# A change to a kernel

A Trainium2 kernel in Tile for eight cores. Each change is traced through the code before it is run; then its result is given, and at the end why.

## The inputs

From the reference program:

~~~python
kernel_name = 'mk_prb_d1_jaxref_r8_5b882e'
~~~

The reference program's inputs, by name, type and shape, before any split over the cores:

~~~text
L0_attn_x: bfloat16 [16, 256, 128]
L0_attn_Wq: bfloat16 [128, 128]
L0_attn_bq: bfloat16 [128]
L0_attn_Wk: bfloat16 [128, 128]
L0_attn_bk: bfloat16 [128]
L0_attn_Wv: bfloat16 [128, 128]
L0_attn_bv: bfloat16 [128]
L0_attn_Wo: bfloat16 [128, 128]
L0_attn_bo: bfloat16 [128]
L0_attn_phase_modulators: bfloat16 [16, 16]
L0_attn_interference_weights: bfloat16 [16]
L0_ffn_gate_w: bfloat16 [8, 128]
L0_ffn_w1: bfloat16 [8, 128, 512]
L0_ffn_b1: bfloat16 [8, 512]
L0_ffn_w2: bfloat16 [8, 512, 128]
L0_ffn_b2: bfloat16 [8, 128]
~~~

## The kernel

This version passes the check below.

~~~python
import itertools
import numpy as np
import concourse.bass as bass
import concourse.tile as tile
from concourse import mybir
from concourse.masks import make_identity
DT = mybir.dt
ALU = mybir.AluOpType
ACT = mybir.ActivationFunctionType
AX = mybir.AxisListType
BF, F32, I32, I16 = DT.bfloat16, DT.float32, DT.int32, DT.int16
ALL = ("core_a", "core_b", "hbm")
NB, SEQ, EMB = 16, 256, 128
NT = NB * SEQ // 128
WL, HD, HPC = 16, 8, 2
NE, DFF, CAP = 8, 512, 640
CB = 8
CT = CB * 2
PIECES = ((0, 0, 2), (0, 2, 8), (1, 0, 8), (0, 8, 16), (1, 8, 14), (1, 14, 16))
SENDS = {3: (0, 8), 4: (8, 14), 5: (14, 16)}
SCALE = 1.0 / float(np.sqrt(HD))
SMAX = 72.0
KERR = 2.7e-18 * 1000000.0
SIDE = {
    (0, 0): "L4 A4 A8 A12", (0, 1): "P0", (0, 2): "Q0", (0, 6): "B4", (0, 7): "X4 B8", (0, 8): "C4 X8", (0, 9): "D4 C8 B12",
    (0, 10): "D8 X12", (0, 11): "C12", (0, 12): "D12",
    (1, 0): "P4 L16", (1, 1): "Q4 P8 M16", (1, 2): "Q8 P12 A16", (1, 3): "Q12 B16 A20", (1, 4): "X16", (1, 5): "C16 B20 A24",
    (1, 6): "D16 X20", (1, 7): "C20 B24 A28", (1, 8): "D20 X24", (1, 9): "C24 B28", (1, 10): "D24 X28", (1, 11): "C28",
    (1, 12): "D28",
    (2, 1): "P16", (2, 2): "Q16 P20", (2, 3): "Q20 P24", (2, 4): "Q24 P28", (2, 5): "Q28",
}
NS = 4
SHIFT = [round(128 * j / NS) for j in range(NS)]
WEIGHT = [round(256 * 2.0 ** (-a / 128)) / 256 for a in SHIFT]
LATE = 2
MOE = (1, 0)
AHEAD = 1000.0
POOL_AHEAD = 3000.0
MARGIN = 2500.0
class Paced:
    def __init__(self, eng, cost):
        self.eng, self.cost, self.t = eng, cost, 0.0
    def __getattr__(self, name):
        call = getattr(self.eng, name)
        def issue(**kw):
            self.t += self.cost(name, kw)
            return call(**kw)
        return issue
def _fast(ap):
    return ap is None or (ap.dtype in (BF, I16) and "PSUM" not in str(ap.space))
def vector_cost(name, kw):
    n = kw["out"].free_size() if "out" in kw else 0
    if name == "bn_stats":
        return 202.0
    if name == "reciprocal":
        return 65.0 + 6.25 * n
    ptr = 60.0 if any(not isinstance(kw.get(z), (int, float, type(None))) for z in ("scalar1", "scalar2", "scalar")) else 0.0
    if name == "tensor_copy":
        return 65.0 + (0.53 if kw["in_"].dtype in (BF, I16) else 1.04) * n
    if name == "tensor_scalar":
        return 65.0 + ptr + (0.294 if _fast(kw["in0"]) else 1.04) * n
    if name == "tensor_tensor":
        return 65.0 + (0.555 if _fast(kw["in0"]) and _fast(kw["in1"]) else 1.04) * n
    return 65.0 + ptr + 1.04 * n
def pool_cost(name, kw):
    n = kw["out"].free_size() if "out" in kw else 64
    if name == "tensor_scalar":
        return (90.0 + 0.93 * n) if n > 200 else 420.0
    if name == "tensor_tensor":
        return 60.0 + 1.95 * n
    return 100.0 + n
def input_shard_spec():
    return {
        "L0_attn_Wq": (None, ALL),
        "L0_attn_Wk": (None, ALL),
        "L0_attn_Wv": (None, ALL),
        "L0_attn_bq": (ALL,),
        "L0_attn_bk": (ALL,),
        "L0_attn_phase_modulators": (None, ALL),
    }
def kernel(tc, ins, outs):
    nc = tc.nc
    ins = {k: v[tuple(slice(None) for _ in v.shape)] for k, v in ins.items()}
    V, G = Paced(nc.vector, vector_cost), Paced(nc.gpsimd, pool_cost)
    S, PE = nc.scalar, nc.tensor
    x = ins["L0_attn_x"]
    out = outs[0][:, :, :]
    groups = [list(range(8))]
    with (
        tc.sbuf_pool(name="const", bufs=1) as cp,
        tc.sbuf_pool(name="work", bufs=2) as wp,
        tc.sbuf_pool(name="epool", bufs=4) as ep,
        tc.sbuf_pool(name="spool", bufs=3) as sp,
        tc.sbuf_pool(name="eoff", bufs=2) as eo,
        tc.sbuf_pool(name="xw", bufs=2) as xw,
        tc.psum_pool(name="ps_s", bufs=2) as ps_s,
        tc.psum_pool(name="ps_pv", bufs=2) as ps_pv,
        tc.psum_pool(name="ps_a", bufs=1) as ps_a,
        tc.psum_pool(name="ps_m", bufs=3) as ps_m,
    ):
        xs = cp.tile([128, NT, EMB], BF, name="xs")
        xv = x.rearrange("b (t p) e -> p (b t) e", p=128)
        wqk = cp.tile([128, 128], BF, name="wqk")
        bqk = cp.tile([128, 1], BF, name="bqk")
        wv = cp.tile([128, HPC * HD], BF, name="wv")
        pm = cp.tile([128, WL, HPC], BF, name="pm")
        iwb = cp.tile([128, WL], BF, name="iwb")
        wst = cp.tile([128, 2, HPC * HD], BF, name="wst")
        xo = cp.tile([128, 4, EMB], BF, name="xo")
        gw = cp.tile([NE, EMB], BF, name="gw")
        b1r = cp.tile([32, 128], BF, name="b1r")
        b2r = cp.tile([NE, EMB], BF, name="b2r")
        bvc = cp.tile([128, 1], BF, name="bvc")
        bor = cp.tile([1, EMB], BF, name="bor")
        wo = cp.tile([128, EMB], BF, name="wo")
        w1s = cp.tile([128, NE, DFF], BF, name="w1s")
        w2s = cp.tile([128, NE, 4, EMB], BF, name="w2s")
        ident = cp.tile([128, 128], BF, name="ident")
        v9 = cp.tile([128, NS, NT, HPC, HD + 1], BF, name="v9")
        hsel = cp.tile([64, HPC], BF, name="hsel")
        cnt = cp.tile([128, NE], F32, name="cnt")
        big = cp.tile([128, 1], F32, name="big")
        flag = cp.tile([1, 1], I32, name="flag")
        nf = WL * HPC
        warm = cp.tile([1, 1], F32, name="warm")
        pmf = cp.tile([128, nf], F32, name="pmf")
        ki = cp.tile([128, nf], I32, name="ki")
        kf = cp.tile([128, nf], F32, name="kf")
        k2 = cp.tile([128, nf], F32, name="k2")
        sn = cp.tile([128, nf], F32, name="sn")
        scl = cp.tile([128, nf], F32, name="scl")
        scb = cp.tile([128, nf], F32, name="scb")
        iw16 = cp.tile([128, WL], F32, name="iw16")
        def rest_of_loads():
            for a, b in ((4, 10), (10, 16), (16, 24), (24, 32)):
                nc.sync.dma_start(out=xs[:, a:b, :], in_=xv[:, a:b, :])
            nc.sync.dma_start(out=gw[:], in_=ins["L0_ffn_gate_w"])
            nc.sync.dma_start(out=b1r[:], in_=ins["L0_ffn_b1"].rearrange("e (j f) -> (e j) f", f=128))
            nc.sync.dma_start(out=b2r[:], in_=ins["L0_ffn_b2"])
            nc.sync.dma_start(out=bvc[:], in_=ins["L0_attn_bv"].unsqueeze(1))
            nc.sync.dma_start(out=bor[:], in_=ins["L0_attn_bo"].unsqueeze(0))
            nc.sync.dma_start(out=wo[:], in_=ins["L0_attn_Wo"])
            nc.sync.dma_start(out=w1s[:], in_=ins["L0_ffn_w1"].rearrange("e d f -> d e f"))
            for e in range(NE):
                nc.sync.dma_start(out=w2s[:, e], in_=ins["L0_ffn_w2"][e].rearrange("(j p) d -> p j d", p=128))
        def constants():
            nc.sync.dma_start(out=xs[:, 0:4, :], in_=xv[:, 0:4, :])
            nc.scalar.dma_start(out=pm[:], in_=ins["L0_attn_phase_modulators"].unsqueeze(0).broadcast_to([128, WL, HPC]))
            for j, nm in enumerate(("L0_attn_Wq", "L0_attn_Wk")):
                nc.sync.dma_start(out=wst[:, j], in_=ins[nm])
            nc.vector.memset(warm[:], 0.0)
            S.activation(out=warm[:], in_=warm[:], func=ACT.Sin)
            nc.vector.memset(bqk[:], 0.0)
            for j, nm in enumerate(("L0_attn_bq", "L0_attn_bk")):
                for h in range(HPC):
                    nc.sync.dma_start(out=bqk[64 * j + 32 * h : 64 * j + 32 * h + HD, :],
                                      in_=ins[nm][h * HD : (h + 1) * HD].unsqueeze(1))
            nc.sync.dma_start(out=wv[:], in_=ins["L0_attn_Wv"])
            nc.sync.dma_start(out=iwb[:], in_=ins["L0_attn_interference_weights"].unsqueeze(0).broadcast_to([128, WL]))
            nc.gpsimd.memset(wqk[:], 0.0)
            make_identity(nc, ident[:])
            G.tensor_copy(out=pmf[:].rearrange("p (h w) -> p w h", h=HPC), in_=pm[:])
            G.tensor_scalar(out=ki[:], in0=pmf[:], scalar1=float(1 / np.pi), scalar2=None, op0=ALU.mult)
            G.tensor_copy(out=kf[:], in_=ki[:])
            for c in (3.140625, float(np.pi - 3.140625)):
                G.tensor_scalar(out=k2[:], in0=kf[:], scalar1=c, scalar2=None, op0=ALU.mult)
                G.tensor_tensor(out=pmf[:], in0=pmf[:], in1=k2[:], op=ALU.subtract)
            S.activation(out=sn[:], in_=pmf[:], func=ACT.Sin)
            S.activation(out=warm[:], in_=warm[:], func=ACT.Exp)
            for j in range(2):
                G.tensor_copy(out=wqk[:, 64 * j : 64 * j + 64].rearrange("p (h c) -> p h c", h=2)[:, :, 0:HD],
                              in_=wst[:, j].rearrange("p (h d) -> p h d", h=HPC))
            G.tensor_tensor(out=sn[:], in0=sn[:], in1=sn[:], op=ALU.mult)
            G.tensor_scalar(out=scl[:], in0=sn[:], scalar1=-SCALE, scalar2=SCALE, op0=ALU.mult, op1=ALU.add)
            G.tensor_scalar(out=scb[:], in0=scl[:], scalar1=float(128.0 / np.log(2.0)), scalar2=None, op0=ALU.mult)
            nc.gpsimd.memset(v9[:, 0], 1.0)
            nc.gpsimd.memset(hsel[:], 0.0)
            for h in range(HPC):
                nc.gpsimd.memset(hsel[32 * h : 32 * h + 32, h : h + 1], 1.0)
            G.tensor_scalar(out=iw16[:], in0=iwb[:], scalar1=1.0 / WL, scalar2=None, op0=ALU.mult)
        def ln_stats(src, n, tag):
            st = wp.tile([128, n, 6], F32, name="st" + tag)
            for t in range(n):
                V.bn_stats(out=st[:, t, :], in_=src[:, t, :])
            yield
            sm = wp.tile([128, n], F32, name="sm" + tag)
            V.tensor_tensor(out=sm[:], in0=st[:, :, 1], in1=st[:, :, 4], op=ALU.add)
            df = wp.tile([128, n], F32, name="df" + tag)
            V.tensor_tensor(out=df[:], in0=st[:, :, 1], in1=st[:, :, 4], op=ALU.subtract)
            vs = wp.tile([128, n], F32, name="vs" + tag)
            V.tensor_tensor(out=vs[:], in0=st[:, :, 2], in1=st[:, :, 5], op=ALU.add)
            V.tensor_tensor(out=df[:], in0=df[:], in1=df[:], op=ALU.mult)
            V.scalar_tensor_tensor(out=vs[:], in0=df[:], scalar=32.0, in1=vs[:], op0=ALU.mult, op1=ALU.add)
            V.tensor_scalar(out=vs[:], in0=vs[:], scalar1=1.0 / 128, scalar2=1e-5, op0=ALU.mult, op1=ALU.add)
            yi = wp.tile([128, n], I32, name="yi" + tag)
            V.tensor_scalar(out=yi[:], in0=vs[:].bitcast(I32), scalar1=1, scalar2=None, op0=ALU.arith_shift_right)
            V.tensor_scalar(out=yi[:], in0=yi[:], scalar1=-1.0, scalar2=float(0x5F3759DF), op0=ALU.mult, op1=ALU.add)
            rs = wp.tile([128, n], F32, name="rs" + tag)
            y = yi[:].bitcast(F32)
            for it in range(3):
                t = wp.tile([128, n], F32, name="nt" + tag)
                V.scalar_tensor_tensor(out=t[:], in0=y, scalar=-0.5, in1=y, op0=ALU.mult, op1=ALU.mult)
                V.tensor_tensor(out=t[:], in0=t[:], in1=vs[:], op=ALU.mult)
                V.scalar_tensor_tensor(out=rs[:], in0=t[:], scalar=1.5, in1=y, op0=ALU.add, op1=ALU.mult)
                y = rs[:]
            nm = wp.tile([128, n], F32, name="nm" + tag)
            V.scalar_tensor_tensor(out=nm[:], in0=sm[:], scalar=-0.5, in1=rs[:], op0=ALU.mult, op1=ALU.mult)
            yield sm, rs, nm
        traced = set()
        qT = cp.tile([64, NT * 128], BF, name="qT")
        kT = cp.tile([64, NT * 128], BF, name="kT")
        ssb = {}
        traced = set()
        st = {}
        def scores(g, h):
            st["ps", g] = []
            for b in (g // 2, g // 2 + 1):
                ps = ps_s.tile([128, 2, SEQ], F32, name="ps")
                for kt in range(2):
                    PE.matmul(ps[:, kt], lhsT=kT[32 * h : 32 * h + HD, (2 * b + kt) * 128 : (2 * b + kt + 1) * 128],
                              rhs=qT[32 * h : 32 * h + HD, b * SEQ : (b + 1) * SEQ], start=True, stop=True)
                st["ps", g].append(ps)
        def scores_out(g, h, first=False):
            for b, ps in zip((g // 2, g // 2 + 1), st["ps", g]):
                key = (h, b // CB)
                if key not in ssb:
                    ssb[key] = sp.tile([128, CB, 2, SEQ], F32, name="s")
                if first:
                    V.tensor_copy(out=ssb[key][:, b % CB, 0], in_=ps[:, 0])
                    S.copy(out=ssb[key][:, b % CB, 1], in_=ps[:, 1])
                else:
                    V.tensor_copy(out=ssb[key][:, b % CB], in_=ps[:])
                traced.add((h, b))
        def stage(kind, g, first=False):
            if kind == "L":
                n = {0: 4, 4: 12, 16: 16}[g]
                it = ln_stats(xs[:, g : g + n, :], n, f"_{g}")
                st["ln"] = it if g == 16 else list(it)[-1]
                st["g0"] = g
                if g == 16:
                    next(it)
            elif kind == "M":
                st["ln"] = list(st["ln"])[-1]
            elif kind == "A":
                _, rs, nm = st["ln"]
                xn = st["xn", g] = wp.tile([128, 4, EMB], BF, name="xn")
                for t in range(4):
                    i = g - st["g0"] + t
                    if first and t % 2:
                        S.activation(out=xn[:, t, :], in_=xs[:, g + t, :], func=ACT.Identity, scale=rs[:, i : i + 1],
                                     bias=nm[:, i : i + 1])
                    else:
                        (V if first else G).tensor_scalar(out=xn[:, t, :], in0=xs[:, g + t, :], scalar1=rs[:, i : i + 1],
                                                          scalar2=nm[:, i : i + 1], op0=ALU.mult, op1=ALU.add)
            elif kind == "B":
                pt = st["pt", g] = ps_m.tile([128, 512], BF, name="mm")
                for t in range(4):
                    PE.transpose(pt[:, 128 * t : 128 * t + 128], st["xn", g][:, t, :], ident[:])
            elif kind == "X":
                xnT = st["xnT", g] = wp.tile([128, 512], BF, name="xnT")
                V.tensor_copy(out=xnT[:], in_=st["pt", g][:])
                pq = st["pq", g] = ps_m.tile([128, 512], F32, name="mm")
                PE.matmul(pq[:], lhsT=wqk[:], rhs=xnT[:], start=True, stop=True)
            elif kind == "C":
                pq = st["pq", g]
                for o in ((0, 256), (256, 512)) if first else ((0, 512),):
                    cols = slice(g * 128 + o[0], g * 128 + o[1])
                    V.tensor_scalar(out=qT[:, cols], in0=pq[0:64, o[0] : o[1]], scalar1=bqk[0:64, :], scalar2=None, op0=ALU.add)
                    if first:
                        S.activation(out=kT[:, cols], in_=pq[64:128, o[0] : o[1]], func=ACT.Identity, bias=bqk[64:128, :])
                    else:
                        V.tensor_scalar(out=kT[:, cols], in0=pq[64:128, :], scalar1=bqk[64:128, :], scalar2=None, op0=ALU.add)
                scores(g, 0)
                pvv = st["pvv", g] = ps_m.tile([128, 4, HPC, HD], F32, name="mm")
                for t in range(4):
                    PE.matmul(pvv[:, t], lhsT=st["xnT", g][:, t * 128 : (t + 1) * 128], rhs=wv[:], start=True, stop=True)
            elif kind == "D":
                scores_out(g, 0, first)
                V.tensor_copy(out=v9[:, 0, g : g + 4, :, 0:HD], in_=st["pvv", g][:])
                if g % 16 == 12:
                    for j in range(1, NS):
                        G.tensor_scalar(out=v9[:, j, g - 12 : g + 4], in0=v9[:, 0, g - 12 : g + 4], scalar1=WEIGHT[j],
                                        scalar2=0.0, op0=ALU.mult, op1=ALU.add)
            elif kind == "P":
                scores(g, 1)
            elif kind == "Q":
                scores_out(g, 1)
        nrm = cp.tile([128, NT, 2, HPC], F32, name="nrm")
        def norms(g):
            cols = slice(g * 128, g * 128 + 512)
            sq = cp.tile([64, 2, 512], BF, name="sq")
            V.tensor_tensor(out=sq[:, 0], in0=qT[:, cols], in1=qT[:, cols], op=ALU.mult)
            V.tensor_tensor(out=sq[:, 1], in0=kT[:, cols], in1=kT[:, cols], op=ALU.mult)
            yield
            pn = ps_m.tile([128, 4, 2, HPC], F32, name="mm")
            for t in range(4):
                for j in range(2):
                    PE.matmul(pn[:, t, j], lhsT=sq[:, j, 128 * t : 128 * t + 128], rhs=hsel[:], start=True, stop=True)
            yield
            V.tensor_copy(out=nrm[:, g : g + 4], in_=pn[:])
        def check_range():
            nb16 = cp.tile([128, NT * 2 * HPC], BF, name="nb16")
            V.tensor_scalar(out=nb16[:], in0=nrm[:].rearrange("p t j h -> p (t j h)"), scalar1=1.01, scalar2=None, op0=ALU.mult)
            yield
            pn = ps_m.tile([128, 128], BF, name="mm")
            PE.transpose(pn[:], nb16[:], ident[:])
            yield
            nmx = cp.tile([128, 1], BF, name="nmx")
            V.tensor_reduce(out=nmx[:], in_=pn[:], axis=AX.X, op=ALU.max)
            yield
            pr1 = ps_m.tile([1, 128], BF, name="mm")
            PE.transpose(pr1[:], nmx[:], ident[:])
            yield
            bm = cp.tile([1, NB, 2, HPC], F32, name="bm")
            pv4 = pr1[:].rearrange("p (b t j) -> p b t j", b=NB, t=2)
            row = cp.tile([1, NB, 2, 2 * HPC], F32, name="nrow")
            V.tensor_copy(out=row[:], in_=pv4)
            V.tensor_tensor(out=bm[:].rearrange("p b j h -> p b (j h)"), in0=row[:, :, 0], in1=row[:, :, 1], op=ALU.max)
            bp = cp.tile([1, NB, HPC], F32, name="bp")
            V.tensor_tensor(out=bp[:], in0=bm[:, :, 0], in1=bm[:, :, 1], op=ALU.mult)
            ok = cp.tile([1, NB, HPC], F32, name="okr")
            V.tensor_scalar(out=ok[:], in0=bp[:], scalar1=(SMAX / SCALE) ** 2, scalar2=None, op0=ALU.is_le)
            okm = cp.tile([1, 1], F32, name="okm")
            V.tensor_reduce(out=okm[:], in_=ok[:].rearrange("p b h -> p (b h)"), axis=AX.X, op=ALU.min)
            nc.vector.memset(big[:], 0.0)
            V.tensor_scalar(out=big[0:1, :], in0=okm[:], scalar1=-1.0, scalar2=1.0, op0=ALU.mult, op1=ALU.add)
        base = cp.tile([128, 4, EMB], BF, name="base")
        base_all = cp.tile([128, 8, 4, EMB], BF, name="base_all")
        def moe():
            onesb = cp.tile([128, 128], BF, name="onesb")
            nc.gpsimd.memset(onesb[:], 1.0)
            tri = cp.tile([128, 128], BF, name="tri")
            nc.gpsimd.memset(tri[:], 1.0)
            nc.gpsimd.affine_select(out=tri[:], in_=tri[:], compare_op=ALU.is_ge, fill=0.0, base=0,
                            pattern=[[1, 128]], channel_multiplier=-1)
            lt = cp.tile([128, 8, 8], F32, name="lt")
            nc.gpsimd.memset(lt[:], 1.0)
            nc.gpsimd.affine_select(out=lt[:], in_=lt[:], compare_op=ALU.is_gt, fill=0.0, base=0,
                            pattern=[[1, 8], [-1, 8]], channel_multiplier=0)
            sel = cp.tile([128, 8], F32, name="sel")
            G.tensor_copy(out=sel[:].unsqueeze(1), in_=lt[:, bass.ds(pid, 1), :])
            ewt = cp.tile([128, NE], F32, name="ewt")
            nc.gpsimd.iota(ewt[:], pattern=[[-1, NE]], base=NE, channel_multiplier=0, allow_small_or_imprecise_dtypes=True)
            siw = cp.tile([128, 1], F32, name="siw")
            V.tensor_reduce(out=siw[:], in_=iw16[:], axis=AX.X, op=ALU.add)
            sm, rs, nm = list(ln_stats(xo[:], 4, "_o"))[-1]
            xno = wp.tile([128, 4, EMB], BF, name="xn")
            for t in range(4):
                G.tensor_scalar(out=xno[:, t, :], in0=xo[:, t, :], scalar1=rs[:, t : t + 1],
                                scalar2=nm[:, t : t + 1], op0=ALU.mult, op1=ALU.add)
            yield
            pg = ps_m.tile([128, 512], BF, name="mm")
            PE.transpose(pg[:, 0:NE], gw[:], ident[0:NE, 0:NE])
            PE.transpose(pg[:, 128:160], b1r[:], ident[0:32, 0:32])
            gT = cp.tile([128, NE], BF, name="gT")
            V.tensor_copy(out=gT[:], in_=pg[:, 0:NE])
            b1s = cp.tile([128, 32], F32, name="b1s")
            V.tensor_copy(out=b1s[:], in_=pg[:, 128:160])
            pt = ps_m.tile([128, 512], BF, name="mm")
            for t in range(4):
                PE.transpose(pt[:, 128 * t : 128 * t + 128], xo[:, t, :], ident[:])
            xoT = wp.tile([128, 512], BF, name="xnT")
            V.tensor_copy(out=xoT[:], in_=pt[:])
            pt2 = ps_m.tile([128, 512], BF, name="mm")
            for t in range(4):
                PE.transpose(pt2[:, 128 * t : 128 * t + 128], xno[:, t, :], ident[:])
            xnoT = wp.tile([128, 512], BF, name="xnT")
            V.tensor_copy(out=xnoT[:], in_=pt2[:])
            yield
            pl = ps_m.tile([128, 5, NE], F32, name="mm")
            for t in range(4):
                PE.matmul(pl[:, t], lhsT=xoT[:, 128 * t : 128 * t + 128], rhs=gT[:], start=True, stop=True)
            PE.matmul(pl[:, 4], lhsT=onesb[:], rhs=gT[:], start=True, stop=True)
            gs = cp.tile([128, NE], F32, name="gs")
            V.tensor_scalar(out=gs[:], in0=pl[:, 4], scalar1=-0.5, scalar2=None, op0=ALU.mult)
            lgt = cp.tile([128, 4, NE], F32, name="lgt")
            for t in range(4):
                V.scalar_tensor_tensor(out=lgt[:, t], in0=gs[:], scalar=sm[:, t : t + 1], in1=pl[:, t], op0=ALU.mult, op1=ALU.add)
            V.tensor_tensor(out=lgt[:], in0=lgt[:], in1=rs[:].unsqueeze(2).broadcast_to([128, 4, NE]), op=ALU.mult)
            mx = cp.tile([128, 4], F32, name="mx")
            V.tensor_reduce(out=mx[:], in_=lgt[:], axis=AX.X, op=ALU.max)
            V.tensor_tensor(out=lgt[:], in0=lgt[:], in1=mx[:].unsqueeze(2).broadcast_to([128, 4, NE]), op=ALU.subtract)
            mk = cp.tile([128, 4, NE], F32, name="mk")
            V.scalar_tensor_tensor(out=mk[:], in0=lgt[:], scalar=0.0, in1=ewt[:].unsqueeze(1).broadcast_to([128, 4, NE]),
                                   op0=ALU.is_equal, op1=ALU.mult)
            fm = cp.tile([128, 4], F32, name="fm")
            V.tensor_reduce(out=fm[:], in_=mk[:], axis=AX.X, op=ALU.max)
            mkb = cp.tile([128, 4, NE], BF, name="mkb")
            V.tensor_tensor(out=mkb[:], in0=mk[:], in1=fm[:].unsqueeze(2).broadcast_to([128, 4, NE]), op=ALU.is_equal)
            for _ in range(3):
                yield
            ex = cp.tile([128, 4, NE], F32, name="ex")
            S.activation(out=ex[:], in_=lgt[:], func=ACT.Exp)
            zz = cp.tile([128, 4], F32, name="zz")
            V.tensor_reduce(out=zz[:], in_=ex[:], axis=AX.X, op=ALU.add)
            pr = cp.tile([128, 4], F32, name="pr")
            V.reciprocal(out=pr[:], in_=zz[:])
            yield
            pc = ps_m.tile([128, 5, NE], F32, name="mm")
            for t in range(4):
                PE.matmul(pc[:, 4], lhsT=onesb[:], rhs=mkb[:, t], start=(t == 0), stop=(t == 3))
            for t in range(4):
                for t2 in range(t + 1):
                    PE.matmul(pc[:, t], lhsT=(tri if t2 == t else onesb)[:], rhs=mkb[:, t2], start=(t2 == 0), stop=(t2 == t))
            V.tensor_copy(out=cnt[:], in_=pc[:, 4])
            rk = cp.tile([128, 4, NE], F32, name="rk")
            V.tensor_copy(out=rk[:], in_=pc[:, 0:4])
            cnt_all = cp.tile([128, 8, NE], F32, name="cnt_all")
            with tc.collective(replica_groups=groups, shared_outs=[cnt_all[:]], sems=1) as cc:
                inc = cc.remote_dma_broadcast_einops(cnt_all[:], cnt[:], remote_sem=cc.sems[0], repeat="R p f -> S p R f")
                cc.wait_inc(cc.sems[0], inc, acquire=[cnt_all[:]])
            yield
            off = cp.tile([128, 8, NE], F32, name="off")
            for _ in range(3):
                yield
            V.tensor_tensor(out=off[:], in0=cnt_all[:], in1=sel[:].unsqueeze(2).broadcast_to([128, 8, NE]), op=ALU.mult)
            offs = cp.tile([128, NE], F32, name="offs")
            V.tensor_reduce(out=offs[:], in_=off[:].rearrange("p r e -> p e r"), axis=AX.X, op=ALU.add)
            V.tensor_tensor(out=rk[:], in0=rk[:], in1=offs[:].unsqueeze(1).broadcast_to([128, 4, NE]), op=ALU.add)
            gate = cp.tile([128, 4, NE], F32, name="gate")
            V.scalar_tensor_tensor(out=gate[:], in0=rk[:], scalar=CAP + 0.5, in1=mkb[:], op0=ALU.is_lt, op1=ALU.mult)
            V.tensor_tensor(out=gate[:], in0=gate[:], in1=pr[:].unsqueeze(2).broadcast_to([128, 4, NE]), op=ALU.mult)
            gateb = cp.tile([128, 4, NE], BF, name="gateb")
            V.tensor_copy(out=gateb[:], in_=gate[:])
            pgt = ps_m.tile([NE, 512], BF, name="mm")
            for t in range(4):
                PE.transpose(pgt[:, 128 * t : 128 * t + 128], gateb[:, t], ident[:])
            bvr = cp.tile([128, 128], BF, name="bvr")
            V.tensor_scalar(out=bvr[:], in0=onesb[:], scalar1=bvc[:], scalar2=None, op0=ALU.mult)
            pb = ps_m.tile([128, 2, EMB], F32, name="mm")
            PE.matmul(pb[:, 0], lhsT=bvr[:], rhs=wo[:], start=True, stop=True)
            PE.matmul(pb[:, 1], lhsT=onesb[0:1, :], rhs=bor[:], start=True, stop=True)
            crow = cp.tile([128, EMB], F32, name="crow")
            V.tensor_scalar(out=crow[:], in0=pb[:, 0], scalar1=siw[:], scalar2=None, op0=ALU.mult)
            V.tensor_tensor(out=crow[:], in0=crow[:], in1=pb[:, 1], op=ALU.add)
            gateT = cp.tile([NE, 512], BF, name="gateT")
            V.tensor_copy(out=gateT[:], in_=pgt[:])
            yield
            pb2 = ps_m.tile([128, 4, EMB], F32, name="mm")
            for t in range(4):
                PE.matmul(pb2[:, t], lhsT=gateT[:, 128 * t : 128 * t + 128], rhs=b2r[:], start=True, stop=True)
            acc = cp.tile([128, 4, EMB], F32, name="macc")
            G.tensor_tensor(out=acc[:], in0=xo[:], in1=crow[:].unsqueeze(1).broadcast_to([128, 4, EMB]), op=ALU.add)
            yield
            V.tensor_tensor(out=acc[:], in0=pb2[:], in1=acc[:], op=ALU.add)
            st["experts"] = True
            for e in range(NE):
                hts = []
                def hidden(j):
                    ph = ps_m.tile([128, 512], F32, name="mm")
                    PE.matmul(ph[:], lhsT=w1s[:, e, 128 * j : 128 * j + 128], rhs=xnoT[:], start=True, stop=True)
                    return j, ph
                def relu(j, ph):
                    ht = cp.tile([128, 512], BF, name=f"ht{j}")
                    V.tensor_scalar(out=ht[:], in0=ph[:], scalar1=b1s[:, 4 * e + j : 4 * e + j + 1], scalar2=0.0,
                                    op0=ALU.add, op1=ALU.max)
                    hts.append(ht)
                two = [hidden(0), hidden(1)]
                yield True
                for z in two:
                    relu(*z)
                two = [hidden(2), hidden(3)]
                yield True
                for z in two:
                    relu(*z)
                py = ps_m.tile([128, 4, EMB], F32, name="mm")
                for t in range(4):
                    for j in range(4):
                        PE.matmul(py[:, t], lhsT=hts[j][:, 128 * t : 128 * t + 128], rhs=w2s[:, e, j], start=(j == 0),
                                  stop=(j == 3))
                yield True
                ge = cp.tile([128, 4, EMB], F32, name="ge")
                V.tensor_tensor(out=ge[:], in0=py[:], in1=gate[:, :, e : e + 1].broadcast_to([128, 4, EMB]), op=ALU.mult)
                G.tensor_tensor(out=(base if e == NE - 1 else acc)[:], in0=ge[:], in1=acc[:], op=ALU.add)
            yield
            with tc.collective(replica_groups=groups, shared_outs=[base_all[:]], sems=1) as cc:
                inc = cc.remote_dma_broadcast_einops(base_all[:], base[:], remote_sem=cc.sems[0], repeat="R p t f -> S p R t f")
                cc.wait_inc(cc.sems[0], inc, acquire=[base_all[:]])
            st["moe"] = act + 9000.0
            yield
        def guard():
            steps = [norms(g) for g in range(0, NT, 4)]
            for i in range(len(steps) + 2):
                for z in steps[max(0, i - 2) : i + 1]:
                    next(z, None)
                yield
            for _ in check_range():
                yield
            every = cp.tile([128, 8], F32, name="every")
            with tc.collective(replica_groups=groups, shared_outs=[every[:]], sems=1) as cc:
                inc = cc.remote_dma_broadcast_einops(every[:].unsqueeze(2), big[:], remote_sem=cc.sems[0], repeat="R p f -> S p R f")
                cc.wait_inc(cc.sems[0], inc, acquire=[every[:]])
            for _ in range(4):
                yield
            V.tensor_reduce(out=flag[:], in_=every[0:1, :], axis=AX.X, op=ALU.max)
        comb = cp.tile([128, NT, HPC, HD], BF, name="comb")
        ov = out.rearrange("b (t p) e -> p (b t) e", p=128)
        bav = base_all[:].rearrange("p r t e -> p (r t) e")
        def finish(b0, b1):
            n = 2 * (b1 - b0)
            cTA = cp.tile([128, 2, CT * 128], BF, name="xs")
            cT, cA = cTA[0:16, 0, 0 : n * 128], cTA[:, 1, 0 : n * 128]
            pts = []
            for g in range(0, n + 4, 4):
                if g < n:
                    pt = ps_m.tile([16, 512], BF, name="mm")
                    for t in range(4):
                        PE.transpose(pt[:, 128 * t : 128 * t + 128], comb[:, 2 * b0 + g + t].rearrange("p h d -> p (h d)"), ident[:])
                    pts.append((g, pt))
                if g:
                    g2, pt = pts.pop(0)
                    V.tensor_copy(out=cT[:, g2 * 128 : (g2 + 4) * 128], in_=pt[:])
                    yield
            with tc.collective(replica_groups=groups, shared_outs=[cA], sems=1) as cc:
                inc = cc.remote_dma_broadcast_einops(cA, cT, remote_sem=cc.sems[0], repeat="R p f -> S (R p) f")
                cc.wait_inc(cc.sems[0], inc, acquire=[cA])
            for _ in range(5):
                yield
            while not st.get("moe") or (act < st["moe"] and cur < len(PIECES)):
                yield
            pos = []
            for g in range(0, n + 4, 4):
                if g < n:
                    po = ps_m.tile([128, 4, EMB], F32, name="mm")
                    for t in range(4):
                        PE.matmul(po[:, t], lhsT=cA[:, (g + t) * 128 : (g + t + 1) * 128], rhs=wo[:], start=True, stop=True)
                    pos.append((g, po))
                if g:
                    g2, po = pos.pop(0)
                    ot = wp.tile([128, 4, EMB], BF, name="xn")
                    V.tensor_tensor(out=ot[:], in0=po[:], in1=bav[:, 2 * b0 + g2 : 2 * b0 + g2 + 4, :], op=ALU.add)
                    nc.sync.dma_start(out=ov[:, 2 * b0 + g2 : 2 * b0 + g2 + 4, :], in_=ot[:])
                    yield
        ET = mybir.EngineType
        with tc.manual_schedule(engines={ET.DVE, ET.Pool, ET.Activation, ET.PE, ET.SP}):
            constants()
            stage("L", 0)
            rest_of_loads()
            for kind in "ABXCD":
                stage(kind, 0, True)
            pid = nc.gpsimd.partition_id()
            nc.gpsimd.dma_start(out=xo[:], in_=x[bass.ds(pid * 2, 2), :, :].rearrange("b (t p) e -> p (b t) e", p=128))
        tc.no_sync_barrier()
        order = tc.manual_schedule(engines={ET.PE})
        mit, git, fit = moe(), guard(), iter(())
        unit = [187.0 + 0.833 * (b1 - b0) * 2 * SEQ for _, b0, b1 in PIECES]
        lo, hi = [0] * len(PIECES), [WL] * len(PIECES)
        made, prepared = [], []
        held = 0
        cur, act = 0, 0.0
        def choose():
            t = max(V.t, G.t, act)
            for i in range(max(cur, 1), min(cur + 2, len(PIECES))):
                h, b0, b1 = PIECES[i]
                nw = CB // (b1 - b0)
                if not all((h, b) in traced for b in range(b0, b1)) or hi[i] - lo[i] < 2 or nw > 1:
                    continue
                need = 2.0 * nw * (b1 - b0) * 2 * SEQ + MARGIN
                if i > cur or t + need < act + (hi[i] - lo[i] - 1 - nw) * unit[i]:
                    return i, nw
            return None
        def begin():
            nonlocal held
            pick = choose() if held < 2 else None
            if pick is None:
                return False
            i, nw = pick
            h, b0, b1 = PIECES[i]
            nb = b1 - b0
            hi[i] -= nw
            held += 1
            E = eo.tile([128, CB, 2, SEQ], BF, name="Eo")
            for z in range(nw):
                col = h * WL + hi[i] + z
                G.tensor_scalar(out=E[:, z * nb : (z + 1) * nb].bitcast(I16), in0=ssb[(h, b0 // CB)][:, b0 % CB : b0 % CB + nb],
                                scalar1=scb[:, col : col + 1], scalar2=127.0 * 128.0, op0=ALU.mult, op1=ALU.add)
            made.append((i, list(range(hi[i], hi[i] + nw)), E, nw * nb // 2, G.t))
            return True
        def prepare(until):
            if not made or prepared or made[0][-1] + 1500.0 > until:
                return False
            i, ws, E, hb, t = made.pop(0)
            V.t = max(V.t, t)
            halves = []
            for c in (0, hb):
                n = E[:, c : c + hb]
                forms = [n]
                for j in range(1, NS):
                    e = xw.tile([128, CB // 2, 2, SEQ], BF, name=f"e{j}")[:, 0:hb]
                    eng = G if j == NS - 1 and G.t < V.t - 500.0 else V
                    eng.tensor_scalar(out=e.bitcast(I16), in0=n.bitcast(I16), scalar1=1.0, scalar2=float(SHIFT[j]),
                                      op0=ALU.mult, op1=ALU.add)
                    forms.append(e)
                halves.append(forms)
            prepared.append((i, ws, halves, hb, max(V.t, eng.t)))
            return True
        def accumulate(accp, p, gn, n2, k0):
            for z in range(gn):
                PE.matmul(accp, lhsT=ident[:], rhs=p[:, z * n2 : (z + 1) * n2].rearrange("p t d -> p (t d)"),
                          start=(k0 + z == 0), stop=(k0 + z == WL - 1))
        def piece_done(i, accp):
            nonlocal fit
            h, b0, b1 = PIECES[i]
            V.tensor_copy(out=comb[:, 2 * b0 : 2 * b1, h, :], in_=accp.rearrange("p (t d) -> p t d", d=HD))
            if i in SENDS:
                fit = itertools.chain(fit, finish(*SENDS[i]))
        norms_due, sums, pv, npv, nslot, pet = [], [], None, 0, 0, 0.0
        V.t = G.t = 0.0
        for cur, (h, b0, b1) in enumerate(PIECES):
            if cur == 1:
                order.__enter__()
            nb = b1 - b0
            n2 = 2 * nb
            gsz = min(8, 512 // (n2 * 9))
            accp = ps_a.tile([128, CT * HD], F32, name="accp")[:, 0 : n2 * HD]
            s_ap = ssb[(h, b0 // CB)][:, b0 % CB : b0 % CB + nb]
            group = []
            def slot(k, w, forms):
                nonlocal pv, npv, nslot, pet
                nslot += 1
                for z in SIDE.get((cur, k), "").split():
                    stage(z[0], int(z[1:]))
                pet += (850.0 if len(forms(0)) == 1 else 3350.0) * nb / CB + 350.0
                pet += 450.0 * len(SIDE.get((cur, k), "").split())
                if (cur, k) >= MOE and (nslot % 3 or "experts" not in st):
                    if next(mit, None):
                        pet += 1200.0
                if (cur, k) >= (2, 7) and nslot % 2 == 0:
                    next(git, None)
                next(fit, None)
                j = k % gsz
                gn = min(gsz, WL - (k - j))
                if j == 0:
                    while sum(z[1] is not None for z in norms_due) >= 2:
                        normalise()
                    npv += 1
                    if cur >= 3 and npv % 2:
                        pv = ps_s.tile([128, gn * n2, HD + 1], F32, name="ps")
                    else:
                        pv = ps_pv.tile([128, gn * n2, HD + 1], F32, name="pv")
                    group.clear()
                group.append(w)
                for b in range(nb):
                    es = forms(b)
                    for qt in range(2):
                        for f, e in enumerate(es):
                            for kt in range(2):
                                PE.matmul(pv[:, j * n2 + 2 * b + qt], lhsT=e[:, kt, 128 * qt : 128 * qt + 128],
                                          rhs=v9[:, f, 2 * (b0 + b) + kt, h, :], start=(f == 0 and kt == 0),
                                          stop=(f == len(es) - 1 and kt == 1))
                while sums and sums[0][0] <= nslot and sums[0][1] <= act:
                    _, _, fn, *args = sums.pop(0)
                    fn(*args)
                if j == gn - 1:
                    norms_due.append((act + 50.0 * n2 + 200.0, pv, gn, n2, accp, list(group), k - j))
                    if k == WL - 1:
                        norms_due.append((act, None, cur, accp))
            def normalise():
                _, pv, *args = norms_due.pop(0)
                if pv is None:
                    sums.append((nslot + LATE, V.t + 1500.0, piece_done, *args))
                    return
                gn, n2, accp, ws, k0 = args
                r = wp.tile([128, 56], F32, name="r")[:, 0 : gn * n2]
                V.reciprocal(out=r, in_=pv[:, :, HD])
                if gn > 1 and ws == list(range(ws[0], ws[0] + gn)):
                    V.tensor_tensor(out=r.rearrange("p (w t) -> p w t", w=gn), in0=r.rearrange("p (w t) -> p w t", w=gn),
                                    in1=iw16[:, ws[0] : ws[0] + gn].unsqueeze(2).broadcast_to([128, gn, n2]), op=ALU.mult)
                else:
                    for z, w in enumerate(ws):
                        V.tensor_scalar(out=r[:, z * n2 : (z + 1) * n2], in0=r[:, z * n2 : (z + 1) * n2],
                                        scalar1=iw16[:, w : w + 1], scalar2=None, op0=ALU.mult)
                p = wp.tile([128, 56, HD], BF, name=f"p{k0 // 3 % 2}")[:, 0 : gn * n2]
                V.tensor_tensor(out=p, in0=pv[:, :, 0:HD], in1=r.unsqueeze(2).broadcast_to([128, gn * n2, HD]), op=ALU.mult)
                sums.append((nslot + LATE, V.t + 1500.0, accumulate, accp, p, gn, n2, k0))
            def pace(until):
                while True:
                    if norms_due and norms_due[0][0] <= V.t:
                        normalise()
                    elif V.t >= until:
                        break
                    elif not prepare(until):
                        if norms_due and norms_due[0][0] <= until:
                            V.t = norms_due[0][0]
                        else:
                            break
                while G.t < act + POOL_AHEAD and begin():
                    pass
            k = 0
            while k < WL:
                if lo[cur] < hi[cur]:
                    w = lo[cur]
                    lo[cur] += 1
                    if nb > CB // 2 or w % (CB // nb) == 0:
                        whole = ep.tile([128, CB, 2, SEQ], BF, name="E")
                    E = whole[:, 0:nb] if nb > CB // 2 else whole[:, w * nb % CB : w * nb % CB + nb]
                    S.activation(out=E, in_=s_ap, func=ACT.Exp, scale=scl[:, h * WL + w : h * WL + w + 1])
                    V.t, G.t, pet = max(V.t, act), max(G.t, act), max(pet, act)
                    act += unit[cur]
                    slot(k, w, lambda b: [E[:, b]])
                    k += 1
                    pace(act + AHEAD)
                elif not prepared:
                    assert prepare(1e12)
                while prepared and prepared[0][0] == cur and (prepared[0][-1] + MARGIN < act and pet < act or lo[cur] == hi[cur]):
                    _, ws, halves, hb, _ = prepared[0]
                    z = len(ws) - 1
                    slot(k, ws.pop(), lambda b: [e[:, (z * nb + b) % hb] for e in halves[(z * nb + b) // hb]])
                    k += 1
                    if not ws:
                        prepared.pop(0)
                        held -= 1
                        pace(act + AHEAD)
                    if nb < CB // 2:
                        break
        cur = len(PIECES)
        while norms_due or sums:
            if norms_due:
                normalise()
            while sums:
                _, _, fn, *args = sums.pop(0)
                fn(*args)
        for _ in itertools.chain(mit, git, fit):
            pass
        order.__exit__(None, None, None)
        fv = nc.values_load(flag[0:1, 0:1], min_val=0, max_val=1)
        with tc.If(fv != 0):
            with tc.For_i(0, NB, 1) as b:
                zs = cp.tile([128, HPC, 2, SEQ], F32, name="w2s")
                zqk = cp.tile([HD, HPC, 2, SEQ], BF, name="w1s")
                sb, ac = {}, {}
                for h in range(HPC):
                    zq, zk = zqk[:, h, 0], zqk[:, h, 1]
                    V.tensor_copy(out=zq, in_=qT[32 * h : 32 * h + HD, bass.ds(b * SEQ, SEQ)])
                    V.tensor_copy(out=zk, in_=kT[32 * h : 32 * h + HD, bass.ds(b * SEQ, SEQ)])
                    for qt in range(2):
                        ps = ps_s.tile([128, 2, SEQ], F32, name="ps")
                        PE.matmul(ps[:, 0], lhsT=zq[:, 128 * qt : 128 * qt + 128], rhs=zk, start=True, stop=True)
                        sb[h, qt] = zs[:, h, qt]
                        V.tensor_copy(out=sb[h, qt], in_=ps[:, 0])
                        ac[h, qt] = cp.tile([128, HD], F32, name=f"za{h}{qt}")
                        nc.vector.memset(ac[h, qt][:], 0.0)
                with tc.For_i(0, WL, 1) as w:
                    for h in range(HPC):
                        for qt in range(2):
                            def zt(name, dt=F32, n=SEQ):
                                return (cp if name[0] in "gh" else wp).tile([128, n], dt, name=name)
                            t, u, kq = zt("ge"), zt("ht0"), zt("ht1", I32)
                            V.tensor_scalar(out=t[:], in0=sb[h, qt], scalar1=scl[:, bass.ds(w + h * WL, 1)], scalar2=None, op0=ALU.mult)
                            V.tensor_tensor(out=u[:], in0=t[:], in1=t[:], op=ALU.mult)
                            V.tensor_scalar(out=u[:], in0=u[:], scalar1=KERR, scalar2=None, op0=ALU.mult)
                            V.tensor_scalar(out=kq[:], in0=u[:], scalar1=float(0.5 / np.pi), scalar2=None, op0=ALU.mult)
                            kf2 = zt("ht2")
                            V.tensor_copy(out=kf2[:], in_=kq[:])
                            for c in (6.28125, float(2 * np.pi - 6.28125)):
                                V.scalar_tensor_tensor(out=u[:], in0=kf2[:], scalar=-c, in1=u[:], op0=ALU.mult, op1=ALU.add)
                            S.activation(out=u[:], in_=u[:], func=ACT.Sin, scale=0.5)
                            V.tensor_tensor(out=u[:], in0=u[:], in1=u[:], op=ALU.mult)
                            V.tensor_scalar(out=u[:], in0=u[:], scalar1=-2.0, scalar2=1.0, op0=ALU.mult, op1=ALU.add)
                            V.tensor_tensor(out=t[:], in0=t[:], in1=u[:], op=ALU.mult)
                            mxw = zt("r", F32, 1)
                            V.tensor_reduce(out=mxw[:], in_=t[:], axis=AX.X, op=ALU.max)
                            V.tensor_scalar(out=mxw[:], in0=mxw[:], scalar1=-1.0, scalar2=None, op0=ALU.mult)
                            e = zt("ht3", BF)
                            S.activation(out=e[:], in_=t[:], func=ACT.Exp, bias=mxw[:])
                            pe2 = ps_m.tile([128, 2, 128], BF, name="mm")
                            for kt in range(2):
                                PE.transpose(pe2[:, kt], e[:, 128 * kt : 128 * kt + 128], ident[:])
                            eT = wp.tile([128, 2, 128], BF, name="p0")
                            V.tensor_copy(out=eT[:], in_=pe2[:])
                            pvz = ps_pv.tile([128, HD + 1], F32, name="pv")
                            for kt in range(2):
                                PE.matmul(pvz[:], lhsT=eT[:, kt], rhs=v9[:, 0, bass.ds(b * 2 + kt, 1), h, :], start=(kt == 0), stop=(kt == 1))
                            rz = zt("r", F32, 1)
                            V.reciprocal(out=rz[:], in_=pvz[:, HD : HD + 1])
                            V.tensor_tensor(out=rz[:], in0=rz[:], in1=iw16[:, bass.ds(w, 1)], op=ALU.mult)
                            V.scalar_tensor_tensor(out=ac[h, qt][:], in0=pvz[:, 0:HD], scalar=rz[:], in1=ac[h, qt][:],
                                                   op0=ALU.mult, op1=ALU.add)
                for h in range(HPC):
                    for qt in range(2):
                        V.tensor_copy(out=comb[:, bass.ds(b * 2 + qt, 1), h, :], in_=ac[h, qt][:].unsqueeze(1))
            for z in ((0, 8), (8, 16)):
                for _ in finish(*z):
                    pass
~~~

## The check

Each version is built for the chip and then run in the instruction-level simulator with its race detector on. The run must end, and the outputs must be finite and agree with the reference within bounds. A version can fail by a data race, a semaphore race, a deadlock, NaN or inf, wrong values, a read of memory that it has not written, or a refusal by the build. The simulator fills memory that was never written with NaN and refuses most reads of bytes that still belong to an earlier tile. Tile gives a tile its slot at its first write; tiles of one tag take their slots in the order in which the code first writes them, while other ready work may be reordered; a deadlock over slots is found when the kernel is built. The race detector takes semaphore waits and drains, with what follows from them, as order. Queue order serves between TensorE's matmuls and transposes, except in the row-tile case below; on another engine it does not order a compute instruction's write after an earlier compute instruction's read, whatever the distance. It also counts as data races, when nothing orders them, two engines on one PSUM bank and 32-partition quadrant, reads included; two matmuls from different row tiles of one tiling mode into one bank and quadrant; and two Pool instructions in which different Q7 cores both read or both write the same 16 partitions, the cores being counted from each operand's start partition. A wait on an engine's compute instruction covers its earlier compute instructions. Most reads of SBUF or PSUM bytes last written under another tensor's name are refused, padding included.

## Change 1, to the kernel above

~~~diff
--- before.py
+++ after.py
@@ -16,24 +16,23 @@
 NE, DFF, CAP = 8, 512, 640
 CB = 8
 CT = CB * 2
-PIECES = ((0, 0, 2), (0, 2, 8), (1, 0, 8), (0, 8, 16), (1, 8, 14), (1, 14, 16))
-SENDS = {3: (0, 8), 4: (8, 14), 5: (14, 16)}
+PIECES = ((0, 0, 2), (1, 0, 2), (0, 2, 8), (1, 2, 8), (0, 8, 16), (1, 8, 14), (1, 14, 16))
+SENDS = {4: (0, 8), 5: (8, 14), 6: (14, 16)}
 SCALE = 1.0 / float(np.sqrt(HD))
 SMAX = 72.0
 KERR = 2.7e-18 * 1000000.0
 SIDE = {
-    (0, 0): "L4 A4 A8 A12", (0, 1): "P0", (0, 2): "Q0", (0, 6): "B4", (0, 7): "X4 B8", (0, 8): "C4 X8", (0, 9): "D4 C8 B12",
-    (0, 10): "D8 X12", (0, 11): "C12", (0, 12): "D12",
-    (1, 0): "P4 L16", (1, 1): "Q4 P8 M16", (1, 2): "Q8 P12 A16", (1, 3): "Q12 B16 A20", (1, 4): "X16", (1, 5): "C16 B20 A24",
-    (1, 6): "D16 X20", (1, 7): "C20 B24 A28", (1, 8): "D20 X24", (1, 9): "C24 B28", (1, 10): "D24 X28", (1, 11): "C28",
-    (1, 12): "D28",
-    (2, 1): "P16", (2, 2): "Q16 P20", (2, 3): "Q20 P24", (2, 4): "Q24 P28", (2, 5): "Q28",
+    (0, 0): "L4 A4 A8 A12", (0, 1): "P0", (0, 2): "Q0", (0, 6): "B4", (0, 8): "X4 B8", (0, 10): "C4 X8", (0, 12): "D4 C8 B12",
+    (0, 14): "D8 X12", (1, 0): "C12", (1, 2): "D12", (1, 6): "P4", (1, 8): "Q4 P8 L16", (1, 12): "Q8 P12",
+    (2, 0): "Q12 M16 A16", (2, 1): "B16 A20", (2, 2): "X16", (2, 3): "C16 B20 A24", (2, 4): "D16 X20", (2, 5): "C20 B24 A28",
+    (2, 6): "D20 X24", (2, 7): "C24 B28", (2, 8): "D24 X28", (2, 9): "C28", (2, 10): "D28",
+    (3, 1): "P16", (3, 2): "Q16 P20", (3, 3): "Q20 P24", (3, 4): "Q24 P28", (3, 5): "Q28",
 }
 NS = 4
 SHIFT = [round(128 * j / NS) for j in range(NS)]
 WEIGHT = [round(256 * 2.0 ** (-a / 128)) / 256 for a in SHIFT]
 LATE = 2
-MOE = (1, 0)
+MOE = (2, 0)
 AHEAD = 1000.0
 POOL_AHEAD = 3000.0
 MARGIN = 2500.0
@@ -550,7 +549,7 @@
         cur, act = 0, 0.0
         def choose():
             t = max(V.t, G.t, act)
-            for i in range(max(cur, 1), min(cur + 2, len(PIECES))):
+            for i in range(cur, min(cur + 2, len(PIECES))):
                 h, b0, b1 = PIECES[i]
                 nw = CB // (b1 - b0)
                 if not all((h, b) in traced for b in range(b0, b1)) or hi[i] - lo[i] < 2 or nw > 1:
@@ -607,7 +606,7 @@
         norms_due, sums, pv, npv, nslot, pet = [], [], None, 0, 0, 0.0
         V.t = G.t = 0.0
         for cur, (h, b0, b1) in enumerate(PIECES):
-            if cur == 1:
+            if cur == 2:
                 order.__enter__()
             nb = b1 - b0
             n2 = 2 * nb
@@ -625,7 +624,7 @@
                 if (cur, k) >= MOE and (nslot % 3 or "experts" not in st):
                     if next(mit, None):
                         pet += 1200.0
-                if (cur, k) >= (2, 7) and nslot % 2 == 0:
+                if (cur, k) >= (3, 7) and nslot % 2 == 0:
                     next(git, None)
                 next(fit, None)
                 j = k % gsz
@@ -634,7 +633,7 @@
                     while sum(z[1] is not None for z in norms_due) >= 2:
                         normalise()
                     npv += 1
-                    if cur >= 3 and npv % 2:
+                    if cur >= 4 and npv % 2:
                         pv = ps_s.tile([128, gn * n2, HD + 1], F32, name="ps")
                     else:
                         pv = ps_pv.tile([128, gn * n2, HD + 1], F32, name="pv")
~~~

### Trace

1. The hunks, in order.
 - PIECES goes from six to seven: 0 (0,0,2), 1 (1,0,2), 2 (0,2,8), 3 (1,2,8), 4 (0,8,16), 5 (1,8,14), 6 (1,14,16). SENDS keys become 4, 5, 6. This touches `ssb`, `accp` widths and `comb`.
 - SIDE is re-timed. It moves the stages that write `xn`, `xnT`, `mm`, `qT`, `kT`, `v9`, `ps` and `s`.
 - MOE goes from (1,0) to (2,0), which starts `moe()` later.
 - `choose` scans from `cur` instead of `max(cur, 1)`.
 - `order.__enter__()`, the manual TensorE order, moves to cur 2.
 - The guard threshold becomes (3,7).
 - The borrowing of `ps_s` for `pv` starts at cur 4.

2. PIECES and SENDS. Are the scores of each piece traced before it starts?
 - Piece 1 needs `ssb[(1,0)]` with b 0 and 1. Q0 at (0,2) writes them.
 - Piece 2 needs D4 (0,12), D8 (0,14) and D12 (1,2).
 - Piece 3 needs Q4 (1,8), Q8 (1,12) and Q12 (2,0).
 - Piece 4 needs D16, D20, D24 and D28, the last at (2,10).
 - Pieces 5 and 6 need Q16 to Q28, at (3,2) to (3,5).
 - SENDS: (0,8) at piece 4 needs both heads for b 0..7, which pieces 0 to 3 supply. (8,14) after piece 5 and (14,16) after piece 6 have both heads too.
 Every producer is coded ahead of its consumer.

3. The `s` tag has 3 buffers and four tiles, first written in the order (0,0), (1,0), (0,1) at D16 (2,4), (1,1) at Q16 (3,2). The fourth takes the slot of (0,0), whose last readers belong to piece 2. All of those are coded before cur 3, so this slot reuse follows code order.

4. `choose`. For nb=2, `nw = CB // (b1 - b0)` is 4, and `nw > 1` skips the piece. Dropping `max(cur,1)` therefore cannot select piece 0 or 1. At cur 1, after D12, piece 2 (nb 6, nw 1) can be chosen, and `v9[:, j]` for tiles 0..15 is written in that same D12. Nothing unwritten is read.

5. The `xn` tag has 2 buffers. First-write order is now xn0, xn4, xn8, xn12, xn16 (A16 at (2,0)), xno (first `moe` step, same slot), xn20, xn24, xn28.
 - xn16 takes the slot released by B8 at (0,8), and xno the one released by B12 at (0,12).
 - At (2,1) the text is "B16 A20", so xn16 is transposed before xn20 needs room.
 - At (2,3) "C16 B20 A24" puts B20 before A24, and xno's transposes are at (2,1).
 Each release precedes the need on TensorE.

6. The `mm` tag has 3 buffers.
 - In the first phase: (0,6) pt4; (0,8) pq4, pt8; (0,10) pvv4, pq8; (0,12) pvv8, pt12; (0,14) pq12; (1,0) pvv12. At most two or three are live, and each is drained by a V copy or add coded near its successor.
 - At (2,1), pt16 stays live until X16's copy at (2,2), while `moe` step 2 takes pg, pt and pt2. If pt2 must reuse pt16's slot, it waits for the `tensor_copy` of X16.
 That copy also needs an `xnT` slot, so the `xnT` tag has to be examined.

7. The `xnT` tag lives in `wp`, opened with `bufs=2`. Three places write it: stage X (`xnT = st["xnT", g] = wp.tile([128, 512], BF, name="xnT")`), and in `moe` both `xoT = wp.tile([128, 512], BF, name="xnT")` and `xnoT = wp.tile([128, 512], BF, name="xnT")`. Readers:
 - Stage X's tile: `PE.matmul(pq[:], lhsT=wqk[:], rhs=xnT[:]...)`, then the pvv matmuls in stage C.
 - xoT: `PE.matmul(pl[:, t], lhsT=xoT[...]...)`, after the second `yield` of `moe`.
 - xnoT: every `hidden(j)` of all eight experts, much later.

8. Which slot runs which `moe` step? The call is guarded by `(cur, k) >= MOE and (nslot % 3 or "experts" not in st)`. "experts" is set only after `acc` has been formed, so every slot from (2,0) advances one step.
 - (2,0): step 1, through xno.
 - (2,1): step 2, which writes xoT and then xnoT.
 - (2,2): step 3, which holds the pl matmuls reading xoT.
 In `slot`, the SIDE loop comes before `next(mit, None)`. SIDE now has `(2, 2): "X16"`, so at (2,2) X16 is coded first and the pl matmuls after it.

9. Slots of `xnT` at that point. First-write order is xnT0, xnT4, xnT8, xnT12, xoT, xnoT, xnT16.
 - xnT8 and xnT12 are finished by C8 (0,12) and C12 (1,0), so xoT and xnoT occupy both buffers.
 - xnT16's `tensor_copy` on VectorE therefore needs xoT or xnoT released. xnoT waits for the experts. xoT waits for step 3's four pl matmuls.

10. Can TensorE run the pl matmuls first? `order = tc.manual_schedule(engines={ET.PE})` is entered by `if cur == 2: order.__enter__()`, before slot (2,0). From there TensorE keeps code order: `PE.matmul(pq[:], ... rhs=xnT[:])` of X16, then pl of step 3. So the pq matmul waits for xnT16's copy, the copy waits for a slot, the slot waits for the pl matmuls, and those stand behind pq. The circle closes. No timing choice opens it: the V and G clocks do not gate the SIDE loop or `next(mit)` here, and the tag's first writes keep code order, so xnT16 cannot pass xoT or xnoT.

11. Could the earlier schedule have had the same circle, which would mean the model of the tag is wrong? With MOE at (1,0), steps 1, 2 and 3 fell at (1,0), (1,1) and (1,2), while X16 was at (1,4). The pl matmuls were coded two slots before xnT16, so xoT was free and only xnoT stayed held. Stage X then ran on the one remaining buffer: X16 (1,4), C16 (1,5), X20 (1,6), C20 (1,7), each C ahead of the next X. The same accounting gives no circle there.

12. Remaining hunks, briefly. The guard at (3,7) comes after all C stages, the last at (2,9), so `qT` and `kT` are complete. The `ps_s` borrowing at cur 4 follows the last scores, P28 at (3,4), and Q28 at (3,5). Neither adds a fault.

13. Weighing. The finding is a slot wait on `xnT` caught between X16 and `moe` step 3, both at (2,2), under a fixed TensorE order. It holds on every schedule and is found when the kernel is built, so nothing can precede it in simulation. No race or wrong value was found on the other hunks. The one assumption is that the manual schedule holds TensorE to code order, as its name and use suggest. The forecast is a deadlock over slots at the build.

Verdict before the run: it deadlocks (chance of passing: 4 in 100).

### Result

The version deadlocked.

~~~text
concourse.bass_interp.DeadlockException: Deadlock detected!
Tile sq_2374 (needed by I-2375, InstTensorTensor from kernel.py::46) is waiting for a slot of tag 'sq' (without tag= or offset=, a tile's tag is its name) of pool 'const' (bufs=1); all of that tag's slots are held by sq_2294.
Tile xnT_1090 (needed by I-1091, InstTensorCopy from kernel.py::46) is waiting for a slot of tag 'xnT' (without tag= or offset=, a tile's tag is its name) of pool 'work' (bufs=2); all of that tag's slots are held by xnT_972, xnT_979.
Tile xn_1253 (needed by I-1254, InstTensorScalarPtr from kernel.py::46) is waiting for a slot of tag 'xn' (without tag= or offset=, a tile's tag is its name) of pool 'work' (bufs=2); all of that tag's slots are held by xn_1161, xn_955.
Tile e1_1649 (needed by I-1650, InstTensorScalarPtr from kernel.py::46) is waiting for a slot of tag 'e1' (without tag= or offset=, a tile's tag is its name) of pool 'xw' (bufs=2); all of that tag's slots are held by e1_1292, e1_1298.
Tile e2_1651 (needed by I-1652, InstTensorScalarPtr from kernel.py::46) is waiting for a slot of tag 'e2' (without tag= or offset=, a tile's tag is its name) of pool 'xw' (bufs=2); all of that tag's slots are held by e2_1294, e2_1300.
Tile Eo_1515 (needed by I-1516, InstTensorScalarPtr from kernel.py::46) is waiting for a slot of tag 'Eo' (without tag= or offset=, a tile's tag is its name) of pool 'eoff' (bufs=2); all of that tag's slots are held by Eo_1086, Eo_645.
Tile e3_1653 (needed by I-1654, InstTensorScalarPtr from kernel.py::46) is waiting for a slot of tag 'e3' (without tag= or offset=, a tile's tag is its name) of pool 'xw' (bufs=2); all of that tag's slots are held by e3_1296, e3_1302.
Tile E_1304 (needed by I-1305, InstActivation from kernel.py::696) is waiting for a slot of tag 'E' (without tag= or offset=, a tile's tag is its name) of pool 'epool' (bufs=4); all of that tag's slots are held by E_1088, E_1141, E_1198, E_1233.
[cut]
~~~

## Trying a fix

Trace steps 9 and 10 found this circle: `xnT_1090` is X16's copy, and `xnT_972` and `xnT_979` are xoT and xnoT. The other printed waits likely follow from it; the message is cut. The repair tried here codes the pl matmuls before X16, so A16 and later stages regain their former offsets from MOE.

~~~diff
--- before.py
+++ after.py
@@ -25,6 +25,7 @@
     (0, 0): "L4 A4 A8 A12", (0, 1): "P0", (0, 2): "Q0", (0, 6): "B4", (0, 8): "X4 B8", (0, 10): "C4 X8", (0, 12): "D4 C8 B12",
     (0, 14): "D8 X12", (1, 0): "C12", (1, 2): "D12", (1, 6): "P4", (1, 8): "Q4 P8 L16", (1, 12): "Q8 P12",
-    (2, 0): "Q12 M16 A16", (2, 1): "B16 A20", (2, 2): "X16", (2, 3): "C16 B20 A24", (2, 4): "D16 X20", (2, 5): "C20 B24 A28",
-    (2, 6): "D20 X24", (2, 7): "C24 B28", (2, 8): "D24 X28", (2, 9): "C28", (2, 10): "D28",
+    (2, 0): "Q12", (2, 1): "M16", (2, 2): "A16", (2, 3): "B16 A20", (2, 4): "X16", (2, 5): "C16 B20 A24",
+    (2, 6): "D16 X20", (2, 7): "C20 B24 A28", (2, 8): "D20 X24", (2, 9): "C24 B28", (2, 10): "D24 X28", (2, 11): "C28",
+    (2, 12): "D28",
     (3, 1): "P16", (3, 2): "Q16 P20", (3, 3): "Q20 P24", (3, 4): "Q24 P28", (3, 5): "Q28",
 }
~~~

The pl matmuls now stand at (2,2) and X16 at (2,4), so xoT is free and each C precedes the next X. The `xn` order becomes xno, xn16, xn20, with every transpose coded ahead of its reuse. D28 at (2,12) still precedes P16 and piece 4. The offsets match the passing kernel's piece 1. What remains is a fault the deadlock hid in the seven pieces, whose paced V and G clocks now differ. Chance of passing: 77 in 100.

The patched version passed the check.

The run confirms that the patched version builds and passes; it was not run on a chip. It cures the fault and gives up only the earlier start of these stages. "`xnT_1090` is X16's copy" is false: that is X16's tile, and the copy is I-1091. M16 moved too, a shift no run tested alone. Moving only X16 and its successors one slot later would also put `pl` first; that was not run.

## Why change 1 failed

A slot of a tag is free only after the last access of the tile that holds it, here its last reader, and under `tc.manual_schedule(engines={ET.PE})` TensorE runs in code order. So the matmuls that release a slot must be coded before any matmul that needs the tile taking it. The first half comes from Tile's slot rule, the second from the use of the manual schedule in the code. Here the `mm` tag gives the same order by itself: `pq` of X16 is coded before `pl`, both are tiles of `mm`, and the first writes of one tag keep code order. In the former kernel `pl` at (1,2) stood two slots ahead of X16 at (1,4), which protected these lines.

On a chip. The build stops while the instructions are being ordered, so no program exists and nothing reaches a chip.

The trace in hindsight. The forecast was right. Steps 7 to 10 decided it, and they hold.

The assumption named in step 13, that the manual schedule holds TensorE to code order, rested on a name, and the deadlock does not test it. The circle does not need it either: `pl` cannot be first written before `pq`, since both are tiles of `mm`. Step 6 left open whether `pt2` must reuse `pt16`'s slot. `xnoT`, which is copied from `pt2`, already held its buffer in the message, so `pt2` had its slot. The patched version passed with the seven pieces kept, so the check finds no second fault in it; one that the moved stages removed as well is not excluded.

To carry over. When a change re-times side work against another generator, and a manual TensorE order or a tag that their matmuls share keeps those matmuls in code order, list by code order who first writes each shared tag and check that every matmul freeing a slot is coded before the matmul that needs the tile taking that slot.
